# A change to a kernel

A Trainium2 kernel in raw Bass. Each change is traced through the code before it is run; then its result is given, and at the end why.

## The inputs

From the reference program:

~~~python
kernel_name = 'mk_xattn_ffn_d2_seqx_r8_d462a8'
~~~

The reference program's inputs, by name, type and shape:

~~~text
x: float32 [16, 128, 128]
ctx_1024: float32 [16, 128, 128]
L0_xattn_WQ: float32 [128, 128]
L0_xattn_WK: float32 [128, 128]
L0_xattn_WV: float32 [128, 128]
L0_xattn_WO: float32 [128, 128]
L0_xattn_bO: float32 [128]
L0_ffn_rw1: float32 [128, 128]
L0_ffn_rb1: float32 [128]
L0_ffn_rw2: float32 [128, 8]
L0_ffn_rb2: float32 [8]
L0_ffn_ew1: float32 [8, 128, 256]
L0_ffn_eb1: float32 [8, 256]
L0_ffn_ew2: float32 [8, 256, 128]
L0_ffn_eb2: float32 [8, 128]
L1_xattn_Wq: float32 [128, 128]
L1_xattn_bq: float32 [128]
L1_xattn_Wk: float32 [128, 128]
L1_xattn_bk: float32 [128]
L1_xattn_Wv: float32 [128, 128]
L1_xattn_bv: float32 [128]
L1_xattn_Wo: float32 [128, 128]
L1_xattn_bo: float32 [128]
L1_ffn_sim_matrix: float32 [128, 16]
L1_ffn_gates: float32 [16]
L1_ffn_q_proj: float32 [16, 128, 128]
L1_ffn_k_proj: float32 [16, 128, 128]
L1_ffn_v_proj: float32 [16, 128, 128]
L1_ffn_o_proj: float32 [16, 128, 128]
~~~

## The kernel

This version passes the check below. Parts that the changes do not touch are left out, as marked.

~~~python
import concourse.bass as bass
from concourse import mybir
from contextlib import ExitStack
import numpy as np
F32, F32R, BF16, U32 = mybir.dt.float32, mybir.dt.float32r, mybir.dt.bfloat16, mybir.dt.uint32
ALU = mybir.AluOpType
ACT = mybir.ActivationFunctionType
AX = mybir.AxisListType
B, S, D = 16, 128, 128
H, HD = 16, 8
KD = 4
QUADS, PER = 4, 4
# ... lines 13 to 15 left out
HC = H0 // 128
E1 = 16
G, GT = 4, 4
GW = GT * S
# ... lines 20 to 23 left out
def r2(ap):
    return ap.bitcast(F32)
class Core:
    def __init__(self, nc, ctx):
        self.nc, self.ctx, self.phases = nc, ctx, 0
        self.bank = [ctx.enter_context(nc.psum_tensor(f"bank{i}", [128, 512], F32)) for i in range(8)]
        self.rooms, self.ew_place, self.proj_place = ExitStack(), ExitStack(), ExitStack()
        self.x = self.sb("x_res", [128, B, D])
    def sb(self, name, shape, dt=F32):
        return self.ctx.enter_context(self.nc.sbuf_tensor(name, shape, dt))
# ... lines 34 to 36 left out
    def at(self, stack, name, shape, dt=F32):
        return stack.enter_context(self.nc.sbuf_tensor(f"{name}_{self.phases}", shape, dt))
# ... lines 39 to 49 left out
def chain(eng, sem):
    count = [0]
    def link(ins):
        count[0] += 1
        ins.then_inc(sem, 1)
        eng.wait_ge(sem, count[0])
    return link
PASSED = []
def stand(eng, sem, value):
    eng.wait_ge(sem, value)
    eng.sem_inc(PASSED[-1], 1)
def setup(nc, k, a):
    sb, sem = k.sb, k.sem
# ... lines 63 to 65 left out
    k.mask1 = sb("mask1", [128, S])
    k.mask_qk = sb("mask_qk", [128, PER, S], BF16)
    k.ones = sb("ones", [128, 128])
    k.iota = sb("iota", [128, E1])
# ... lines 70 to 75 stand in the diff
    loads = [(k.x[:], a["x"]), (k.ident[:], a["c_ident"]), (k.mask1[:], a["c_mask"]),
             (k.iota[:], a["c_iota"]), (k.rope[:], a["c_rope"])]
    for n in range(2):
        k.wq.append(sb(f"wq{n}", [128, 128]))
# ... lines 80 to 82 left out
    k.bq = sb("bq", [128, 128])
    k.bkv = sb("bkv", [128, 256])
    k.sim = sb("sim", [128, E1])
    k.gates = sb("gates", [128, E1])
# ... lines 87 to 96 left out
    k.sig = sb("sig", [128, E1])
# ... lines 98 to 119 left out
    s_load, s_pool, s_c, s_z = sem("setup_load"), sem("setup_pool"), sem("setup_dve"), sem("zeroed")
    with nc.Block() as block:
        @block.sync
        def _(sp):
            for dst, src in loads:
                sp.dma_start(dst, src).then_inc(s_load, 16)
            sp.wait_ge(s_load, 16 * len(loads))
            for group, done in zip(later, k.weights_in):
                for dst, src in group:
                    sp.dma_start(dst, src).then_inc(done, 16)
        @block.gpsimd
        def _(pool):
# ... lines 132 to 141 stand in the diff
            dve.tensor_copy(k.mask_qk[:], k.mask1[:].unsqueeze(1).broadcast_to([128, PER, S])).then_inc(s_c, 1)
            dve.wait_ge(s_c, 3)
def zero_pads(pool, k, done):
    for n in range(2):
        pool.memset(r2(k.kpad[n][:]), 0.0).then_inc(done, 1)
        pool.memset(r2(k.qpad[n][:]), 0.0).then_inc(done, 1)
        pool.memset(k.vaug[n][:], 0.0).then_inc(done, 1)
    pool.wait_ge(done, 6)
    for n in range(2):
# ... lines 151 to 160 stand in the diff
    k.qpad = [sb(f"qpad{n}", [128, H, SLOTS], F32R) for n in range(2)]
    k.kexp = [sb(f"kexp{n}", [128, QUADS, PER, S], F32R) for n in range(2)]
    k.q2exp = [sb(f"q2exp{n}", [128, QUADS, PER, S], F32R) for n in range(2)]
    k.vaug = [sb(f"vaug{n}", [128, H, SLOTS]) for n in range(2)]
    k.ctxc = sb("ctxc", [128, 2, S])
    k.qraw = sb("qraw", [128, 2, D])
    k.kvraw = sb("kvraw", [128, 2, 2 * D])
# ... lines 168 to 184 left out
    sb = k.room()
    k.tn, k.tT = sb("t", [128, B, D]), sb("tT", [128, B, S])
    k.stat16, k.mv16, k.rstd16 = sb("stat16", [128, B, 6]), sb("mv16", [128, B, 2]), sb("rstd16", [128, B])
    k.wT, k.wpad = sb("wT", [128, B * S], F32R), sb("wpad", [128, B, 128], F32R)
    k.lg, k.ex, k.sel, k.tmp, k.best = (sb(s, [128, B, E1]) for s in ("logits", "ex", "chosen", "tmp", "best"))
# ... lines 190 to 192 left out
    k.yT = sb("yT", [128, GW])
# ... lines 194 to 200 left out
        k.th, k.tl = sb("tT_high", [128, B, S], F32R), sb("tT_low", [128, B, S], F32R)
        k.silu = sb("router_silu", [128, G, GW])
def attention(nc, k, a, n):
    rope = n == 1
    if n:
        attention_room(k)
        s_z = k.sem("zeroed_again")
        with nc.Block() as block:
            @block.gpsimd
            def _(pool):
# ... lines 211 to 218 stand in the diff
    (xn_r, kv_r, kvc_r, xt_r, xtc_r, q_r, qc_r, kpad_r, ktr_r, kd_r, qpad_r, qtr_r, q1_r, vaug_r,
     s_r, max_r, slot_r, rez_r, q2tr_r, q2_r, st_r, exp_r, prob_r, pv_r, pvc_r, otr_r, on_r, ot_r, otc_r, op_r,
     res_r, var_r, rstd_r, kspin_r, khi_r, qspin_r, qhi_r, den_r, slot0_r, stat_r, bias_r, bo_r, qbias_r) = map(sem, (
        "xn", "kv", "kv_copied", "xT", "xT_copied", "q", "q_copied", "kpad", "k_turned", "kd",
        "qpad", "q_turned", "q1", "vaug", "scores", "max", "slots", "rezeroed", "q2_turned", "q2",
        "scoresT", "exp", "probs", "pv", "pv_copied", "pv_turned", "o", "oT", "oT_copied", "outproj",
        "residual", "var", "rstd", "k_spun", "k_high", "q_spun", "q_high", "den", "slot0", "stat", "k_bias", "x_bias", "q_bias"))
    kexp_r = [sem(f"kexp{m}") for m in range(2)]
    ctx_in = [sem(f"ctx_in{m}") for m in range(2)]
    q2exp_r = [sem(f"q2exp{m}") for m in range(2)]
    if n:
        prob_r = exp_r
    def early(b, by=2):
        return isinstance(b, int) and b < by
# ... lines 233 to 240 left out
    def isin(b):
        return not isinstance(b, int) or 0 <= b < B
    with nc.Block() as block:
        @block.sync
        def _(sp):
            def load_ctx(b, par):
                if not early(b):
                    stand(sp, kv_r, b - 1)
                sp.dma_start(k.ctxc[:, par, :], ctxT[:, bass.ds(b * S, S)]).then_inc(ctx_in[par], 16)
            def apart(dst, src, done):
                for j in range(PER):
                    rows = slice(SLOTS * j, SLOTS * (j + 1))
                    sp.dma_start(r2(dst[rows, :, j, :]), r2(src[rows, :, :])).then_inc(done, 16)
            def step(b, m):
                par, p, pp = m % 2, b + 1, 1 - m % 2
                if isin(b + 2):
                    load_ctx(b + 2, par)
                if isin(p):
                    stand(sp, kd_r, p + 1)
                    if not early(p):
                        sp.wait_ge(s_r, QUADS * (p - 1))
                    apart(k.kexp[pp], k.kd[(m + 1) % KD], kexp_r[pp])
                if isin(b):
                    stand(sp, q2_r, b + 1)
                    if not early(b):
                        sp.wait_ge(st_r, QUADS * (b - 1))
                    apart(k.q2exp[par], k.q2[par], q2exp_r[par])
            load_ctx(0, 0)
            steps(sp, step)
        @block.gpsimd
        def _(pool):
            def step(b, m):
                par, p, pp, s = m % 2, b + 1, 1 - m % 2, b - 1
                if isin(p + 1):
                    rstd(pool, k, p + 1, par, var_r, rstd_r)
# ... lines 276 to 291 stand in the diff
                    heads = lambda t: t.rearrange("p (h d) -> p h d", d=HD)
                    v = heads(k.kvraw[:, par, D:2 * D])
                    if rope:
                        pool.tensor_tensor(k.vaug[par][:, :, 0:HD], v, heads(k.bkv[:, D:2 * D]), ALU.add).then_inc(vaug_r, 1)
                    else:
# ... lines 297 to 302 stand in the diff
                        pool.affine_select(out=k.pt[q][:], in_=k.pt[q][:], compare_op=ALU.is_ge, fill=0.0, base=0,
                                           pattern=[[0, PER], [1, S]], channel_multiplier=-1).then_inc(prob_r, 1)
            rstd(pool, k, 0, 0, var_r, rstd_r)
            steps(pool, step)
        @block.scalar
        def _(act):
            def exps(s, quads):
                for q in quads:
                    act.wait_ge(st_r, QUADS * s + q + 1)
                    if not early(s, 1):
                        act.wait_ge(pv_r, QUADS * (s - 1) + q + 1)
                    act.activation(k.pt[q][:], ST[q % 2][:], ACT.Exp, scale=SCALE).then_inc(exp_r, 1)
            def step(b, m):
                par, p, pp, s, t = m % 2, b + 1, 1 - m % 2, b - 1, b - 2
                if isin(p):
                    act.wait_ge(kv_r, p + 1)
                    act.wait_ge(xt_r, p + 1)
                    if not early(p):
                        act.wait_ge(kpad_r, 2 * (p - 1))
                        act.wait_ge(vaug_r, p - 1)
                    act.activation(k.kvraw[:, pp, :], IN[:, 0:256], ACT.Copy).then_inc(kvc_r, 1)
                    if not early(p):
                        act.wait_ge(q_r, p - 1)
                    act.activation(k.xnT[:, pp, :], IN[:, 384:512], ACT.Copy).then_inc(xtc_r, 1)
                if isin(t):
                    act.wait_ge(pv_r, QUADS * (t + 1))
                    if not early(t):
                        act.wait_ge(otr_r, t - 1)
                    act.activation(k.pve[:, par, :], PV[:], ACT.Copy).then_inc(pvc_r, 1)
# ... lines 332 to 343 left out
                if isin(t):
# ... lines 345 to 347 left out
                    act.activation(k.ot[:, par, :], IN[:, 0:128], ACT.Copy).then_inc(otc_r, 1)
                if isin(s):
                    exps(s, (2, 3))
                if isin(b):
# ... lines 352 to 354 left out
                    act.activation(k.q2[par][:], TK[:], ACT.Copy).then_inc(q2_r, 1)
                if isin(p):
                    act.wait_ge(qtr_r, p + 1)
                    if not early(p):
                        act.wait_ge(s_r, QUADS * (p - 1))
                    act.activation(k.q1[pp][:], TQ[:], ACT.Copy).then_inc(q1_r, 1)
            steps(act, step)
        @block.vector
        def _(dve):
            def maxima(b, par, quads):
                for q in quads:
                    dve.wait_ge(s_r, QUADS * b + q + 1)
                    dve.tensor_reduce(k.negm[:, par, PER * q:PER * q + PER],
                                      SC[q % 2][:].rearrange("p (h s) -> p h s", s=S), AX.X, ALU.max,
                                      negate=True).then_inc(max_r, 1)
            def step(b, m):
# ... lines 371 to 376 stand in the diff
                    dve.wait_ge(otr_r, t + 1)
                    pv = TQ[:].rearrange("p (h d) -> p h d", d=SLOTS)
                    dve.reciprocal(k.rden[:, par, :], pv[:, :, HD]).then_inc(den_r, 1)
                    dve.wait_ge(den_r, t + 1)
                    if not early(t):
                        dve.wait_ge(ot_r, t - 1)
                    dve.tensor_tensor(k.on[:, par, :].rearrange("p (h d) -> p h d", d=HD), pv[:, :, 0:HD],
                                      k.rden[:, par, :].unsqueeze(2).broadcast_to([128, H, HD]), ALU.mult).then_inc(on_r, 1)
                if isin(b):
                    maxima(b, par, (2, 3))
                    dve.wait_ge(max_r, QUADS * (b + 1))
                    dve.wait_ge(qtr_r, b + 1)
                    slot = k.qpad[par][:, :, NEGMAX:NEGMAX + 2]
                    dve.tensor_copy(slot[:, :, 0], k.negm[:, par, :]).then_inc(slot0_r, 1)
# ... lines 391 to 406 stand in the diff
                    dve.wait_ge(op_r, t + 1)
                    dve.wait_ge(bo_r, t + 1)
                    xt = tile_of(k.x, t)
                    dve.tensor_tensor(xt, IN[:, 128:256], xt, ALU.add).then_inc(res_r, 1)
# ... lines 411 to 413 left out
        def _(pe):
            def step(b, m):
                par, p, pp, s, t = m % 2, b + 1, 1 - m % 2, b - 1, b - 2
                def pass1(quads):
                    for q in quads:
                        if not early(QUADS * b + q):
                            pe.wait_ge(max_r, QUADS * b + q - 1)
# ... lines 421 to 425 left out
                def pass2(quads):
                    for q in quads:
                        if not early(QUADS * s + q):
                            pe.wait_ge(exp_r, QUADS * s + q - 1)
                        pe.matmul(ST[q % 2][:], k.kd[(m - 1) % KD][:, q, :], k.q2exp[pp][:, q, :, :], start=True,
                                  stop=True).then_inc(st_r, 1)
                if isin(p):
                    pe.wait_ge(ctx_in[pp], 8 * (p - pp) + 16)
                    if not early(p, 1):
                        pe.wait_ge(qc_r, p)
# ... lines 436 to 475 left out
                if isin(t):
                    pe.wait_ge(on_r, t + 1)
                    if isin(p):
                        pe.wait_ge(qc_r, p + 1)
# ... lines 480 to 494 left out
                if isin(p):
                    pe.wait_ge(qpad_r, 2 * (p + 1))
                    if isin(t):
                        pe.wait_ge(on_r, t + 1)
                    turn(pe, TQ, k.qpad[pp], k.identr, qtr_r)
            steps(pe, step)
def turn(pe, bank, pad, identr, done):
    for q in range(QUADS):
        mm = pe.matmul(bank[:, q * S:q * S + S], pad[:, PER * q:PER * q + PER, :], identr[:], start=True, stop=True)
    mm.then_inc(done, 1)
def split(eng, pad, src, hi, lo, first, count, done):
    s3 = src.rearrange("p (h d) -> p h d", d=HD)
    at = lambda n: pad[:, :, n * HD:n * HD + HD]
    eng.tensor_copy(at(hi[0]), s3).then_inc(first, 1)
    stand(eng, first, count + 1)
    eng.tensor_copy(at(hi[1]), r2(at(hi[0]))).then_inc(done, 1)
    eng.tensor_tensor(at(lo), s3, r2(at(hi[0])), ALU.subtract).then_inc(done, 1)
def spin(eng, k, src, which, sem, count):
    t1, t2 = k.rt[:, which, 0, :], k.rt[:, which, 1, :]
    v = lambda x: x.rearrange("p (h d) -> p h d", d=HD)
    half = HD // 2
    cos = k.rope[:, 0:1, :].broadcast_to([128, H, HD])
    sin = k.rope[:, 1:2, :]
    eng.tensor_tensor(v(t1), v(src), cos, ALU.mult).then_inc(sem, 1)
    eng.tensor_tensor(v(t2)[:, :, 0:half], v(src)[:, :, half:HD], sin[:, :, 0:half].broadcast_to([128, H, half]),
                      ALU.mult).then_inc(sem, 1)
    eng.tensor_tensor(v(t2)[:, :, half:HD], v(src)[:, :, 0:half], sin[:, :, half:HD].broadcast_to([128, H, half]),
                      ALU.mult).then_inc(sem, 1)
    eng.wait_ge(sem, count + 3)
    eng.tensor_tensor(t1, t1, t2, ALU.add).then_inc(sem, 1)
    stand(eng, sem, count + 4)
    return t1
def tile_of(t, b):
    return t[:, b, :] if isinstance(b, int) else t[:, bass.ds(b, 1), :].rearrange("p a d -> p (a d)")
def rstd(pool, k, b, par, var_r, rstd_r):
    stand(pool, var_r, b + 1)
    pool.tensor_scalar(k.rstd[:, par, :], k.mv[:, par, 1:2], EPS, None, ALU.add).then_inc(rstd_r, 1)
# ... lines 532 to 537 left out
def normed(dve, k, b, par, out, rstd_r, xn_r, used, used_at):
# ... lines 539 to 541 left out
    dve.tensor_scalar(out, tile_of(k.x, b), k.mv[:, par, 0:1], k.rstd[:, par, :],
                      ALU.subtract, ALU.mult).then_inc(xn_r, 1)
# ... lines 544 to 546 left out
def after(eng, sem, value):
    if not (isinstance(value, int) and value <= 0):
        eng.wait_ge(sem, value)
def halves(k, n):
    return list(zip(k.p1[0:3], k.p1h, k.p1l)) if n else [(k.ew1, k.ew1h, k.ew1l), (k.ew2, k.ew2h, k.ew2l)]
def route(nc, k, n):
# ... lines 553 to 555 left out
     for_exp, exped, wpad_r, turned, out_r, high_r, low_r, sel_r, sq_r, n2_r, n2c_r, sn_r, gate_r) = map(sem, (
        "stat", "mv", "rstd", "pool_chain", "dve_chain", "t", "x_plus_t", "tT", "tT_out", "tT_high", "tT_low",
        "router_up", "router_silu", "logits", "row_norm", "wpad_zero", "for_exp", "exped", "wpad", "w_turned", "wT",
        "w_high", "w_low", "selectors", "sim_squared", "sim_norm2", "sim_norm2_out", "sim_normed", "gate_exp"))
    E = E1 if n else E0
    TR, HR, LG = k.bank[0:4], k.bank[4:6], k.bank[6]
    group = lambda t, g: t[:, g * GT:(g + 1) * GT, :]
    flat = lambda t: t.rearrange("p t s -> p (t s)")
# ... lines 564 to 566 left out
    weights = halves(k, n)
    with nc.Block() as block:
        @block.gpsimd
        def _(pool):
            link = chain(pool, pchain_r)
            pool.memset(r2(k.wpad[:]), 0.0).then_inc(pad_r, 1)
            rows = lambda first: k.ident[:, first:first + E].unsqueeze(2).broadcast_to([128, E, 128])
            pool.wait_ge(pad_r, 1)
            SEL = k.sel1 if n else k.sel0
            pool.tensor_tensor(SEL[:], rows(0), rows(E), ALU.add).then_inc(sel_r, 1)
            pool.wait_ge(sel_r, 1)
            pool.wait_ge(mv_r, B)
            var = k.mv16[:, :, 1]
            link(pool.tensor_scalar(k.rstd16[:], var, EPS, None, ALU.add))
            pool.tensor_tensor(k.rstd16[:], k.rstd16[:], k.mhalf[:], ALU.pow).then_inc(rstd_r, 1)
            pool.wait_ge(rstd_r, 1)
            if n:
                r = k.rn[:, 0, :]
                link(pool.tensor_tensor(r, k.rstd16[:], k.rstd16[:], ALU.mult))
                link(pool.tensor_tensor(r, r, var, ALU.mult))
                link(pool.tensor_scalar(r, r, float(D), TINY, ALU.mult, ALU.max))
                pool.tensor_tensor(r, r, k.mhalf[:], ALU.pow).then_inc(rn_r, 1)
                pool.wait_ge(n2c_r, 1)
                link(pool.tensor_tensor(k.nrm[:, 1, :], k.nrm[:, 0, :], k.mhalf[:, 0:E1], ALU.pow))
                pool.tensor_tensor(k.sn[:], k.sim[:], k.nrm[:, 1, :], ALU.mult).then_inc(sn_r, 1)
            for g in range(G):
                if n == 0:
                    pool.wait_ge(t_r, GT * (g + 1))
                    pool.tensor_tensor(group(k.x, g), group(k.x, g), group(k.tn, g), ALU.add).then_inc(kept_r, 1)
# ... lines 596 to 605 stand in the diff
            for b in range(B):
                dve.wait_ge(stat_r, b + 1)
                dve.bn_aggr(k.mv16[:, b, :], k.stat16[:, b, :]).then_inc(mv_r, 1)
            dve.wait_ge(mv_r, B)
            dve.wait_ge(rstd_r, 1)
# ... lines 611 to 621 stand in the diff
                dve.tensor_scalar(k.nrm[:, 0, :], LG[:, 0:E1], TINY, None, ALU.max).then_inc(n2c_r, 1)
                dve.wait_ge(gate_r, 1)
                link(dve.tensor_scalar(k.sig[:], k.sig[:], 1.0, None, ALU.add))
                link(dve.reciprocal(k.sig[:], k.sig[:]))
# ... lines 626 to 637 left out
            for place in range(2):
                at, first = k.top[:, place, :], k.top[:, 2, :]
# ... lines 640 to 656 left out
            dve.tensor_tensor(ex, lg, wide(top), ALU.subtract).then_inc(for_exp, 1)
            dve.wait_ge(exped, 1)
            link(dve.tensor_tensor(ex, ex, sel, ALU.mult))
            link(dve.tensor_reduce(k.rn[:, 1, :], ex, AX.X, ALU.add))
            link(dve.reciprocal(k.rn[:, 1, :], k.rn[:, 1, :]))
            link(dve.tensor_tensor(ex, ex, wide(k.rn[:, 1, :]), ALU.mult))
# ... lines 663 to 689 stand in the diff
        def _(pe):
            def logits(g):
                for t in range(GT):
                    b = g * GT + t
                    rows = k.silu[:, g, t * S:(t + 1) * S] if n == 0 else k.tT[:, b, :]
                    pe.wait_ge(hrc_r if n == 0 else ttc_r, g + 1)
                    if n:
                        pe.wait_ge(sn_r, 1)
                    pe.matmul(LG[:, b * E:(b + 1) * E], rows, k.sn[:] if n else k.rw2[:], start=True, stop=True)\
                      .then_inc(lg_r, 1)
            if n:
                pe.wait_ge(sq_r, 1)
                pe.matmul(LG[:, 0:E1], k.ones[:], k.sq[:], start=True, stop=True).then_inc(n2_r, 1)
            for g in range(G):
                for t in range(GT):
# ... lines 705 to 718 stand in the diff
                pe.wait_ge(th_r, G)
            for g in range(G):
                for t in range(GT):
# ... lines 722 to 728 stand in the diff
    pe.matmul(out, wh, xh, start=first, stop=False)
    pe.matmul(out, wl, xh, start=False, stop=False)
    return pe.matmul(out, wh, xl, start=False, stop=last)
def experts0(nc, k):
    sem = lambda s: k.sem(f"X0_{s}")
    WB, U, Y, T = k.bank[0:2], k.bank[2:4], k.bank[4], k.bank[5]
    wb_r, u_r, silu_r, hw_r, high_r, low_r, down_r, y_r, yc_r, yt_r, res_r = map(sem, (
        "wB", "up", "silu", "weighted", "high", "low", "down", "y", "y_copied", "yT", "residual"))
    N = E0 * HC
    LAG, Z = 4, 4
# ... lines 739 to 743 left out
    with nc.Block() as block:
        def low(eng, v):
            eng.tensor_tensor(k.zl[v % Z][:], k.hw[v % 2][:], r2(k.zh[v % Z][:]), ALU.subtract).then_inc(low_r, 1)
        @block.gpsimd
        def _(pool):
            with pool.Fori(0, G) as g:
                for v in range(N):
                    u = g * N + v
                    pool.wait_ge(high_r, u + 1)
                    low(pool, v)
        @block.vector
        def _(dve):
            def body(g):
                for v in range(N):
                    u = g * N + v
                    if v == LAG + 4 and not (isinstance(g, int) and g == 0):
                        dve.wait_ge(yt_r, g)
                        xg = k.x[:, bass.ds((g - 1) * GT, GT), :]
                        dve.tensor_tensor(xg, T[:].rearrange("p (t d) -> p t d", d=D), xg, ALU.add).then_inc(res_r, 1)
                    if isinstance(g, int) and g == G:
                        continue
                    e, c = v // HC, v % HC
                    if c == 0:
                        after(dve, wb_r, g * E0 + e + 1)
                    after(dve, silu_r, u + 1)
                    after(dve, low_r, u - 1)
                    dve.tensor_tensor(k.hw[c][:], k.hs[c][:], WB[e % 2][:], ALU.mult).then_inc(hw_r, 1)
            groups(dve, body)
        @block.scalar
        def _(act):
            def body(g):
                def high(u, v):
                    if isinstance(g, int) and u < 0:
                        return
                    act.wait_ge(hw_r, u + 1)
                    after(act, down_r, u + 1 - Z)
# ... lines 780 to 785 stand in the diff
                        after(act, hw_r, u - 1)
# ... lines 787 to 795 stand in the diff
            def body(g):
                first, end = isinstance(g, int) and g == 0, isinstance(g, int) and g == G
                def down(v, u):
                    e, c = v // HC, v % HC
                    if v == 0:
                        if not first:
# ... lines 802 to 804 left out
                    three(pe, Y[:], (k.ew2h[:, e, c, :], k.ew2l[:, e, c, :]), (k.zh[v % Z][:], k.zl[v % Z][:]),
                          False, v == N - 1).then_inc(down_r, 1)
                for v in range(N):
                    u = g * N + v
                    e, c = v // HC, v % HC
                    if not end:
# ... lines 811 to 815 left out
                        at = slice(c * 128, (c + 1) * 128)
# ... lines 817 to 819 left out
                    if v < LAG and not first:
                        down(N - LAG + v, u - LAG)
                        if v == LAG - 1:
                            pe.wait_ge(down_r, g * N)
                            pe.sem_inc(y_r, 1)
                    if v >= LAG and not end:
                        down(v - LAG, u - LAG)
                    if v == LAG + 2 and not first:
                        pe.wait_ge(yc_r, g)
# ... lines 829 to 833 left out
def experts1(nc, k, a):
    sem = lambda s: k.sem(f"X1_{s}")
    QKV, WB, A, M, O = k.bank[0:3], k.bank[3:5], k.bank[5], k.bank[6], k.bank[7]
    (wb_r, z_r, high_r, low_r, used_r, qkvc_r, qkv_r, owb_r, oz_r, oused_r, s_r, max_r, nms_r, exp_r, sum_r, p_r,
     pt_r, ptc_r, vn_r, vnc_r, o_r, oc_r, oT_r, oTc_r, out_r, put_r, sent_r) = map(sem, (
        "qkv_wB", "qkv_z", "qkv_high", "qkv_low", "qkv_used", "qkv_copied", "qkv", "o_wB", "o_z", "o_used", "scores",
# ... lines 840 to 846 stand in the diff
            with sp.Fori(0, G) as g:
                stand(sp, put_r, g + 1)
                sp.dma_start(a["out"][:, bass.ds(g * GT, GT), :], k.x[:, bass.ds(g * GT, GT), :]).then_inc(sent_r, 16)
            sp.wait_ge(sent_r, 16 * G)
        @block.gpsimd
        def _(pool):
            with pool.Fori(0, G) as g:
                for e in range(N):
                    pool.wait_ge(high_r, g * N + e + 1)
                    pool.tensor_tensor(k.zl[e % Z][:], k.hw[e % 2][:], r2(k.zh[e % Z][:]), ALU.subtract).then_inc(low_r, 1)
        @block.vector
        def _(dve):
            def add(g):
                dve.wait_ge(out_r, g + 1)
                xg = k.x[:, bass.ds(g * GT, GT), :]
                dve.tensor_tensor(xg, A[:].rearrange("p (t d) -> p t d", d=D), xg, ALU.add).then_inc(put_r, 1)
            def attend(g, stage):
                if stage == 0:
# ... lines 865 to 868 left out
                    dve.tensor_scalar(k.nm4[:, 0:GT], k.nm4[:, 0:GT], SCALE1, None, ALU.mult).then_inc(nms_r, 1)
                if stage == 1:
                    dve.wait_ge(exp_r, GT * (g + 1))
                    dve.reciprocal(k.nm4[:, 2 * GT:3 * GT], k.nm4[:, GT:2 * GT]).then_inc(sum_r, 1)
                    dve.wait_ge(sum_r, g + 1)
                    p3 = k.probs[:].rearrange("p (t s) -> p t s", s=S)
                    dve.tensor_tensor(p3, p3, k.nm4[:, 2 * GT:3 * GT].unsqueeze(2).broadcast_to([128, GT, S]), ALU.mult)\
                       .then_inc(p_r, 1)
                if stage == 2:
                    dve.wait_ge(o_r, g + 1)
# ... lines 879 to 896 stand in the diff
                    v = (g - 1) * N + e
# ... lines 898 to 908 stand in the diff
            def attend(g, stage):
                if stage == 0:
                    act.wait_ge(vn_r, g + 1)
                    act.activation(k.vt[:], M[:], ACT.Copy).then_inc(vnc_r, 1)
                if stage == 1:
                    act.wait_ge(nms_r, g + 1)
                    for t in range(GT):
                        act.activation(k.probs[:, t * S:t * S + S], A[:, t * S:t * S + S], ACT.Exp, scale=SCALE1,
                                       bias=k.nm4[:, t:t + 1], accum_out=k.nm4[:, GT + t:GT + t + 1]).then_inc(exp_r, 1)
                if stage == 2:
                    act.wait_ge(pt_r, g + 1)
                    act.activation(k.pT[:], M[:], ACT.Copy).then_inc(ptc_r, 1)
            def out(g):
                act.wait_ge(oT_r, g + 1)
# ... lines 923 to 948 stand in the diff
            tile = lambda x, t: x[:, t * S:t * S + S]
# ... lines 950 to 956 stand in the diff
                    pe.wait_ge(qkvc_r, 3 * (g + 1))
                    after(pe, put_r, g)
                    for t in range(GT):
                        mm = pe.matmul(tile(A, t), tile(k.qkv[0], t), tile(k.qkv[1], t), start=True, stop=True)
                    mm.then_inc(s_r, 1)
                    for t in range(GT):
# ... lines 963 to 975 left out
            def out(g):
                pe.wait_ge(oTc_r, g + 1)
                for t in range(GT):
# ... lines 979 to 1032 stand in the diff
    with nc.Block() as block:
        @block.sync
        def _(sp):
            for done, count in zip(k.weights_in, k.weight_loads):
                sp.wait_ge(done, 16 * count)
            sp.dma_start(a["out"], k.x[:]).then_inc(s_out, 16)
            sp.wait_ge(s_out, 16)
# ... lines 1040 to 1091 left out
~~~

## The check

Each version is built for the chip and then run in the instruction-level simulator with its race detector on. The run must end, and the outputs must be finite and agree with the reference within bounds. A version can fail by a data race, a semaphore race, a deadlock, NaN or inf, wrong values, a read of memory that it has not written, or a refusal by the build. The simulator fills memory that was never written with NaN and refuses most reads of bytes that still belong to an earlier tile.

## Change 1, to the kernel above

~~~diff
--- before.py
+++ after.py
@@ -70,6 +70,7 @@
     k.sel0 = sb("sel0", [128, E0, 128], F32R)
     k.sel1 = sb("sel1", [128, E1, 128], F32R)
     k.mhalf = sb("mhalf", [128, B])
+    k.zero = sb("zero", [128, QUADS])
     k.rope = sb("rope", [128, 2, HD])
     k.wq, k.wkv, k.wo, k.bo = [], [], [], []
     everywhere = lambda name: a[name].partition_broadcast(128)
@@ -132,10 +133,11 @@
             zero_pads(pool, k, s_z)
             pool.memset(k.ones[:], 1.0).then_inc(s_pool, 1)
             pool.memset(k.mhalf[:], -0.5).then_inc(s_pool, 1)
-            pool.wait_ge(s_pool, 2)
+            pool.memset(k.zero[:], 0.0).then_inc(s_pool, 1)
+            pool.wait_ge(s_pool, 3)
         @block.vector
         def _(dve):
-            zero_apart(dve, k)
+            zero_apart(dve, k.kexp + k.q2exp)
             dve.wait_ge(s_load, 16 * len(loads))
             dve.tensor_copy(k.identr[:], k.ident[:]).then_inc(s_c, 1)
             dve.tensor_copy(k.identb[:], k.ident[:]).then_inc(s_c, 1)
@@ -151,10 +153,9 @@
         pool.memset(r2(k.kpad[n][:, :, NEGMAX:NEGMAX + 2]), 1.0).then_inc(done, 1)
         pool.memset(k.vaug[n][:, :, HD], 1.0).then_inc(done, 1)
     pool.wait_ge(done, 10)
-def zero_apart(dve, k):
-    for n in range(2):
-        dve.memset(r2(k.kexp[n][:]), 0.0)
-        dve.memset(r2(k.q2exp[n][:]), 0.0)
+def zero_apart(dve, which):
+    for apart in which:
+        dve.memset(r2(apart[:]), 0.0)
 def attention_room(k):
     sb = k.room()
     k.kpad = [sb(f"kpad{n}", [128, H, SLOTS], F32R) for n in range(2)]
@@ -211,8 +212,12 @@
                 zero_pads(pool, k, s_z)
             @block.vector
             def _(dve):
-                zero_apart(dve, k)
+                zero_apart(dve, k.kexp)
                 dve.wait_ge(k.weights_in[0], 16 * k.weight_loads[0])
+            @block.scalar
+            def _(act):
+                for apart in k.q2exp:
+                    act.activation(apart[:], k.zero[:].unsqueeze(2).broadcast_to([128, QUADS, PER * S]), ACT.Copy)
     ctxT = a["ctxT"]
     IN, TK, TQ, SC, ST, PV = k.bank[0], k.bank[1], k.bank[2], k.bank[3:5], k.bank[5:7], k.bank[7]
     sem = lambda s: k.sem(f"L{n}_{s}")
@@ -276,16 +281,6 @@
                 if isin(s):
                     stand(pool, q2tr_r, s + 1)
                     pool.memset(r2(k.qpad[pp][:, :, NEGMAX:NEGMAX + 2]), 0.0).then_inc(rez_r, 1)
-                if isin(p):
-                    if not early(p):
-                        stand(pool, ktr_r, p - 1)
-                    stand(pool, kvc_r, p + 1)
-                    src = k.kvraw[:, pp, 0:D]
-                    if rope:
-                        pool.tensor_tensor(src, src, k.bkv[:, 0:D], ALU.add).then_inc(bias_r, 1)
-                        pool.wait_ge(bias_r, p + 1)
-                        src = spin(pool, k, src, 0, kspin_r, 4 * p)
-                    split(pool, k.kpad[pp], src, (0, 2), 1, khi_r, p, kpad_r)
                 if isin(b):
                     if not early(b):
                         stand(pool, pv_r, QUADS * (b - 1))
@@ -297,6 +292,16 @@
                         pool.tensor_copy(k.vaug[par][:, :, 0:HD], v).then_inc(vaug_r, 1)
                     pool.wait_ge(xn_r, b + 1)
                     pool.tensor_tensor(tile_of(k.x, b), tile_of(k.x, b), k.bo[n][:], ALU.add).then_inc(bo_r, 1)
+                if isin(p):
+                    stand(pool, qc_r, p + 1)
+                    if isin(s):
+                        stand(pool, rez_r, s + 1)
+                    src = k.qraw[:, pp, :]
+                    if rope:
+                        pool.tensor_tensor(src, src, k.bq[:], ALU.add).then_inc(qbias_r, 1)
+                        pool.wait_ge(qbias_r, p + 1)
+                        src = spin(pool, k, src, 1, qspin_r, 4 * p)
+                    split(pool, k.qpad[pp], src, (0, 1), 2, qhi_r, p, qpad_r)
                 if isin(s) and n == 0:
                     for q in range(QUADS):
                         stand(pool, exp_r, QUADS * s + q + 1)
@@ -371,6 +376,16 @@
                 par, p, pp, t = m % 2, b + 1, 1 - m % 2, b - 2
                 if isin(p + 1):
                     moments(dve, k, p + 1, par, stat_r, var_r)
+                if isin(p):
+                    if not early(p):
+                        dve.wait_ge(ktr_r, p - 1)
+                    dve.wait_ge(kvc_r, p + 1)
+                    src = k.kvraw[:, pp, 0:D]
+                    if rope:
+                        dve.tensor_tensor(src, src, k.bkv[:, 0:D], ALU.add).then_inc(bias_r, 1)
+                        dve.wait_ge(bias_r, p + 1)
+                        src = spin(dve, k, src, 0, kspin_r, 4 * p)
+                    split(dve, k.kpad[pp], src, (0, 2), 1, khi_r, p, kpad_r)
                 if isin(b):
                     maxima(b, par, (0, 1))
                 if isin(t):
@@ -391,16 +406,6 @@
                     dve.wait_ge(slot0_r, b + 1)
                     dve.tensor_tensor(slot[:, :, 1], k.negm[:, par, :], r2(slot[:, :, 0]), ALU.subtract)\
                        .then_inc(slot_r, 1)
-                if isin(p):
-                    dve.wait_ge(qc_r, p + 1)
-                    if not early(p):
-                        dve.wait_ge(rez_r, p - 1)
-                    src = k.qraw[:, pp, :]
-                    if rope:
-                        dve.tensor_tensor(src, src, k.bq[:], ALU.add).then_inc(qbias_r, 1)
-                        dve.wait_ge(qbias_r, p + 1)
-                        src = spin(dve, k, src, 1, qspin_r, 4 * p)
-                    split(dve, k.qpad[pp], src, (0, 1), 2, qhi_r, p, qpad_r)
                 if isin(p + 1):
                     normed(dve, k, p + 1, par, k.xn[:, par, :], rstd_r, xn_r, xt_r, b + 1)
                 if isin(t):
@@ -596,10 +601,18 @@
             for i, (whole, high, low) in enumerate(weights):
                 pool.wait_ge(high_r, i + 1)
                 pool.tensor_tensor(low[:], whole[:], r2(high[:]), ALU.subtract).then_inc(low_r, 1)
+            if n == 0:
+                for g in range(G):
+                    pool.wait_ge(th_r, g + 1)
+                    pool.tensor_tensor(group(k.tl, g), group(k.tT, g), r2(group(k.th, g)), ALU.subtract).then_inc(tl_r, 1)
         @block.vector
         def _(dve):
             if n:
                 dve.wait_ge(k.weights_in[0], 16 * k.weight_loads[0])
+            @block.scalar
+            def _(act):
+                for apart in k.q2exp:
+                    act.activation(apart[:], k.zero[:].unsqueeze(2).broadcast_to([128, QUADS, PER * S]), ACT.Copy)
                 dve.tensor_tensor(k.sq[:], k.sim[:], k.sim[:], ALU.mult).then_inc(sq_r, 1)
             for b in range(B):
                 dve.bn_stats(k.stat16[:, b, :], k.x[:, b, :]).then_inc(stat_r, 1)
@@ -611,11 +624,6 @@
             for b in range(B):
                 dve.tensor_scalar(k.tn[:, b, :], k.x[:, b, :], k.mv16[:, b, 0:1], k.rstd16[:, b:b + 1],
                                   ALU.subtract, ALU.mult).then_inc(t_r, 1)
-            if n == 0:
-                for g in range(G):
-                    dve.wait_ge(ttc_r, g + 1)
-                    dve.wait_ge(th_r, g + 1)
-                    dve.tensor_tensor(group(k.tl, g), group(k.tT, g), r2(group(k.th, g)), ALU.subtract).then_inc(tl_r, 1)
             link = chain(dve, chain_r)
             if n:
                 dve.wait_ge(n2_r, 1)
@@ -663,27 +671,29 @@
             dve.wait_ge(pad_r, 1)
             link(dve.tensor_copy(k.wpad[:, :, 0:E], ex))
             dve.tensor_tensor(k.wpad[:, :, E:2 * E], ex, r2(k.wpad[:, :, 0:E]), ALU.subtract).then_inc(wpad_r, 1)
+            for g in range(1, G, 2):
+                dve.wait_ge(turned, g + 1)
+                dve.tensor_copy(k.wT[:, g * GW:(g + 1) * GW], TR[g][:]).then_inc(out_r, 1)
         @block.scalar
         def _(act):
             act.wait_ge(k.weights_in[n], 16 * k.weight_loads[n])
+            for whole, high, _ in weights:
+                act.activation(high[:], whole[:], ACT.Copy).then_inc(high_r, 1)
+            if n:
+                act.wait_ge(sq_r, 1)
+                act.activation(k.sig[:], k.gates[:], ACT.Exp, scale=-1.0).then_inc(gate_r, 1)
+            for g in range(G):
+                act.wait_ge(tt_r, GT * (g + 1))
+                act.activation(flat(group(k.tT, g)), TR[g][:], ACT.Copy).then_inc(ttc_r, 1)
             if n == 0:
                 for g in range(G):
-                    act.wait_ge(tt_r, GT * (g + 1))
-                    act.activation(flat(group(k.tT, g)), TR[g][:], ACT.Copy).then_inc(ttc_r, 1)
-                    act.activation(flat(group(k.th, g)), TR[g][:], ACT.Copy).then_inc(th_r, 1)
                     act.wait_ge(hr_r, g + 1)
                     act.activation(k.silu[:, g, :], HR[g % 2][:], ACT.Silu, bias=k.rb1[:]).then_inc(hrc_r, 1)
-            else:
-                act.wait_ge(sq_r, 1)
-                act.activation(k.sig[:], k.gates[:], ACT.Exp, scale=-1.0).then_inc(gate_r, 1)
                 for g in range(G):
-                    act.wait_ge(tt_r, GT * (g + 1))
-                    act.activation(flat(group(k.tT, g)), TR[g][:], ACT.Copy).then_inc(ttc_r, 1)
-            for whole, high, _ in weights:
-                act.activation(high[:], whole[:], ACT.Copy).then_inc(high_r, 1)
+                    act.activation(flat(group(k.th, g)), TR[g][:], ACT.Copy).then_inc(th_r, 1)
             act.wait_ge(for_exp, 1)
             act.activation(ex, ex, ACT.Exp).then_inc(exped, 1)
-            for g in range(G):
+            for g in range(0, G, 2):
                 act.wait_ge(turned, g + 1)
                 act.activation(k.wT[:, g * GW:(g + 1) * GW], TR[g][:], ACT.Copy).then_inc(out_r, 1)
         @block.tensor
@@ -705,14 +715,13 @@
                     b = g * GT + t
                     pe.wait_ge(t_r, b + 1)
                     pe.transpose(TR[g][:, t * S:t * S + S], k.tn[:, b, :], k.ident[:]).then_inc(tt_r, 1)
-                if g and n:
-                    logits(g - 1)
+            for g in range(G):
                 if n == 0:
                     pe.wait_ge(ttc_r, g + 1)
                     after(pe, hrc_r, g - 1)
                     pe.matmul(HR[g % 2][:], k.rw1[:], flat(group(k.tT, g)), start=True, stop=True).then_inc(hr_r, 1)
-                    if g:
-                        logits(g - 1)
+                if g:
+                    logits(g - 1)
             logits(G - 1)
             pe.wait_ge(wpad_r, 1)
             if n == 0:
@@ -722,7 +731,7 @@
                     mm = pe.matmul(TR[g][:, t * S:t * S + S], k.wpad[:, g * GT + t, :], k.identr[:],
                                    start=True, stop=True)
                 mm.then_inc(turned, 1)
-ATTEND_PE, ATTEND_DVE, ATTEND_ACT = (3, 8, 11), (6, 9, 13), (6, 7, 10)
+ATTEND_PE, ATTEND_DVE, ATTEND_ACT = (3, 9, 12), (6, 10, 14), (6, 8, 11)
 OUT_PE, OUT_AT, ADD_AT = 1, 1, 2
 def three(pe, out, w, x, first, last):
     (wh, wl), (xh, xl) = w, x
@@ -780,6 +789,9 @@
                     act.activation(k.zh[v % Z][:], k.hw[v % 2][:], ACT.Copy).then_inc(high_r, 1)
                 for v in range(N):
                     u = g * N + v
+                    if v == LAG and not (isinstance(g, int) and g == 0):
+                        act.wait_ge(y_r, g)
+                        act.activation(k.yT[:], Y[:], ACT.Copy).then_inc(yc_r, 1)
                     if not (isinstance(g, int) and g == G):
                         e, c = v // HC, v % HC
                         after(act, u_r, u + 1)
@@ -787,9 +799,6 @@
                         act.activation(k.hs[c][:], U[c][:], ACT.Silu, bias=k.eb1[:, e, c:c + 1]).then_inc(silu_r, 1)
                     if not (isinstance(g, int) and g == G and v):
                         high(u - 1, (v - 1) % N)
-                    if v == LAG and not (isinstance(g, int) and g == 0):
-                        act.wait_ge(y_r, g)
-                        act.activation(k.yT[:], Y[:], ACT.Copy).then_inc(yc_r, 1)
             groups(act, body)
         @block.tensor
         def _(pe):
@@ -840,7 +849,6 @@
         "max", "neg_max", "exp", "sum", "probs", "probsT", "probsT_copied", "v_turned", "v_copied", "o", "o_copied",
         "outT", "outT_copied", "out", "out_put", "sent"))
     N, Z = E1, 4
-    known = lambda g, value: isinstance(g, int) and g == value
     with nc.Block() as block:
         @block.sync
         def _(sp):
@@ -879,18 +887,18 @@
                     dve.tensor_copy(k.oT[:], A[:]).then_inc(oc_r, 1)
             def body(g):
                 for e in range(N):
-                    if not known(g, G):
+                    if g != G:
                         v = g * N + e
                         dve.wait_ge(wb_r, v + 1)
                         after(dve, low_r, v - 1)
                         src = k.tT[:, bass.ds(g * GT, GT), :].rearrange("p t s -> p (t s)")
                         dve.tensor_tensor(k.hw[e % 2][:], src, WB[e % 2][:], ALU.mult).then_inc(z_r, 1)
-                    if not known(g, 0):
-                        if e == ADD_AT and not known(g, 1):
+                    if g != 0:
+                        if e == ADD_AT and g != 1:
                             add(g - 2)
                         if e in ATTEND_DVE:
                             attend(g - 1, ATTEND_DVE.index(e))
-                if known(g, 0):
+                if g == 0:
                     return
                 dve.wait_ge(oc_r, g)
                 for e in range(N):
@@ -898,11 +906,8 @@
                     dve.wait_ge(owb_r, v + 1)
                     after(dve, oused_r, v - 1)
                     dve.tensor_tensor(k.hs[e % 2][:], k.oT[:], WB[e % 2][:], ALU.mult).then_inc(oz_r, 1)
-            body(0)
-            body(1)
-            with dve.Fori(2, G) as g:
+            for g in range(G + 1):
                 body(g)
-            body(G)
             add(G - 1)
         @block.scalar
         def _(act):
@@ -923,26 +928,23 @@
                 act.activation(k.yT[:], O[:], ACT.Copy).then_inc(oTc_r, 1)
             def body(g):
                 for e in range(N):
-                    if not known(g, G):
+                    if g != G:
                         v = g * N + e
                         act.wait_ge(z_r, v + 1)
                         after(act, used_r, v + 1 - Z)
                         act.activation(k.zh[e % Z][:], k.hw[e % 2][:], ACT.Copy).then_inc(high_r, 1)
-                    if not known(g, 0):
-                        if e == OUT_AT and not known(g, 1):
+                    if g != 0:
+                        if e == OUT_AT and g != 1:
                             out(g - 2)
                         if e in ATTEND_ACT:
                             attend(g - 1, ATTEND_ACT.index(e))
-                if not known(g, G):
+                if g != G:
                     act.wait_ge(qkv_r, g + 1)
                     after(act, o_r, g)
                     for n in range(3):
                         act.activation(k.qkv[n][:], QKV[n][:], ACT.Copy).then_inc(qkvc_r, 1)
-            body(0)
-            body(1)
-            with act.Fori(2, G) as g:
+            for g in range(G + 1):
                 body(g)
-            body(G)
             out(G - 1)
         @block.tensor
         def _(pe):
@@ -950,7 +952,8 @@
             def weights(bank, e, g, done):
                 pe.matmul(bank[:], k.sel1[:, e, :], k.wT[:, bass.ds(g * GW, GW)], start=True, stop=True).then_inc(done, 1)
             def qkv_weights(g, e):
-                after(pe, z_r, g * N + e - 1)
+                if e >= 2 or g < 2:
+                    after(pe, z_r, g * N + e - 1)
                 weights(WB[e % 2], e, g, wb_r)
             def attend(g, stage):
                 if stage == 0:
@@ -979,54 +982,59 @@
                     mm = pe.transpose(tile(A, t), tile(k.yT, t), k.ident[:])
                 mm.then_inc(out_r, 1)
             def body(g):
-                if not known(g, G):
-                    if not known(g, 0) and not known(g, 1):
-                        pe.wait_ge(oz_r, (g - 1) * N)
-                    qkv_weights(g, 0)
-                    qkv_weights(g, 1)
+                def o_weights(e):
+                    if e >= 2:
+                        pe.wait_ge(oz_r, (g - 1) * N + e - 1)
+                    elif g != G:
+                        pe.wait_ge(z_r, g * N + N - 1 + e)
+                    else:
+                        pe.wait_ge(oz_r, (g - 1) * N - 1 + e)
+                    weights(WB[e % 2], e, g - 1, owb_r)
+                if g != G:
+                    if g < 2:
+                        qkv_weights(g, 0)
+                        qkv_weights(g, 1)
                     after(pe, qkvc_r, 3 * g)
                 for e in range(N):
-                    if not known(g, G):
+                    if g != G:
                         v = g * N + e
                         if e + 2 < N:
                             qkv_weights(g, e + 2)
+                        elif g != 0:
+                            o_weights(e + 2 - N)
                         pe.wait_ge(high_r, v + 1)
                         pe.wait_ge(low_r, v + 1)
                         for bank, high, low in zip(QKV, k.p1h, k.p1l):
                             mm = three(pe, bank[:], (high[:, e, :], low[:, e, :]), (k.zh[e % Z][:], k.zl[e % Z][:]),
                                        e == 0, e == N - 1)
                         mm.then_inc(used_r, 1)
-                    if not known(g, 0):
-                        if e == OUT_PE and not known(g, 1):
+                    if g != 0:
+                        if e == OUT_PE and g != 1:
                             out(g - 2)
                         if e in ATTEND_PE:
                             attend(g - 1, ATTEND_PE.index(e))
-                if not known(g, G):
+                if g != G:
                     pe.wait_ge(used_r, g * N + N)
                     pe.sem_inc(qkv_r, 1)
-                if known(g, 0):
+                if g == 0:
                     return
-                if not known(g, G):
-                    pe.wait_ge(z_r, g * N + N)
-                def o_weights(e):
-                    after(pe, oz_r, (g - 1) * N + e - 1)
-                    weights(WB[e % 2], e, g - 1, owb_r)
-                o_weights(0)
-                o_weights(1)
+                if g == G:
+                    o_weights(0)
+                    o_weights(1)
                 after(pe, oTc_r, g - 1)
                 for e in range(N):
                     v = (g - 1) * N + e
                     if e + 2 < N:
                         o_weights(e + 2)
+                    elif g + 1 < G:
+                        pe.wait_ge(oz_r, v + 1)
+                        qkv_weights(g + 1, e + 2 - N)
                     pe.wait_ge(oz_r, v + 1)
                     pe.matmul(O[:], k.p1[3][:, e, :], k.hs[e % 2][:], start=e == 0, stop=e == N - 1).then_inc(oused_r, 1)
                 pe.wait_ge(oused_r, g * N)
                 pe.sem_inc(oT_r, 1)
-            body(0)
-            body(1)
-            with pe.Fori(2, G) as g:
+            for g in range(G + 1):
                 body(g)
-            body(G)
             out(G - 1)
 def store(nc, k, a):
     s_out = k.sem("out")
~~~

### Trace

1. The diff, in order.
   - Setup adds `k.zero` [128, 4], with a Pool memset and `s_pool` 2 to 3. `zero_apart` takes a list.
   - The attention room's zeroing for n = 1 moves `q2exp` to ScalarE.
   - In the attention loop, the K split (`kpad`, `kpad_r`) moves from Pool to DVE, and the Q split (`qpad`, `qpad_r`) from DVE to Pool.
   - `route`: `tl` moves to Pool. A nested `@block.scalar` appears inside the vector body. ScalarE's order changes, odd `wT` copies go to DVE, and PE splits its loop.
   - `experts0`: the `yT` copy comes earlier in the trip.
   - `experts1`: `known` goes, the runtime loops of DVE, ScalarE and PE are unrolled, and the WB prefetch crosses phases (`wb_r`, `owb_r`, `z_r`, `oz_r`).

2. Who writes `k.zero`? `pool.memset(k.zero[:], 0.0).then_inc(s_pool, 1)`, and `pool.wait_ge(s_pool, 3)` holds Pool inside setup's Block until it lands. Its first use is in a later Block. The ACTIVATE reads 4 × 512 = 2048 elements and writes 4 × 4 × 128 = 2048. The shapes differ in rank, as in `act.activation(k.pt[q][:], ST[q % 2][:], ...)`, where the counts match likewise. Both operands are in SBUF, which ScalarE may access. Closed.

3. Attention, K side on DVE. At p = 2, `dve.wait_ge(ktr_r, 1)` protects `kpad[0]` and `dve.wait_ge(kvc_r, 3)` covers `kvraw`. `split` then waits on `first` before reading the high part. `spin` uses `rt[:, 0]` for K and `rt[:, 1]` for Q, so the two engines use different scratch. No overlap here.

4. Attention, Q side on Pool. At b = 1, p = 2 and s = 0, both p and s have parity 0. `memset(qpad[0] slots)` increments `rez_r` to 1, `stand(pool, rez_r, s + 1)` waits for it, and then the split writes `qpad[0]`. PE's `turn` waits `qpad_r` at 2(p + 1) = 6, which comes after both. The release of the old `qpad[0]` contents comes through `q2tr_r`. PE's lines between 436 and 475 are left out, so the full wait cycle cannot be formed. The printed waits show no cycle.

5. `route`, the vector body after the change reads:
   `if n: dve.wait_ge(k.weights_in[0], ...)`
   `@block.scalar`
   `def _(act): for apart in k.q2exp: act.activation(apart[:], k.zero...)`
   followed at the inner indent by `dve.tensor_tensor(k.sq[:], k.sim[:], k.sim[:], ALU.mult).then_inc(sq_r, 1)`.
   So the square is now in the nested scalar function and is no longer under `if n`. A second `@block.scalar` for the same Block follows with the usual body. The same text appears in the attention hunk after an identical `dve.wait_ge(k.weights_in[0], ...)` line, where it belongs.

6. Which bytes does `k.q2exp` name during `route`? `attention_room` begins `sb = k.room()` and allocates `kexp`, `q2exp` and the rest. The routing room also has `sb = k.room()` and allocates `tn`, `tT`, `wT`, `wpad` and more. The class keeps `self.rooms` as an ExitStack, and attention for n = 1 calls `attention_room(k)` again and re-zeros its pads. That is consistent with rooms taking each other's place. The body of `room` is left out. If it closes the old stack, `q2exp` (8 KiB per partition each, 16 KiB in all) lies over routing buffers: `tn` alone is 16 × 128 × 4 = 8 KiB, `tT` 8 KiB, `wT` 8 KiB, `wpad` 8 KiB.

7. Is the zeroing ordered with those buffers' users? The ACTIVATEs have no `then_inc` and no wait ahead of them in the nested function. Pool at the same time starts `pool.memset(r2(k.wpad[:]), 0.0).then_inc(pad_r, 1)`. DVE writes `tn` after `rstd_r`, PE reads `tn` after `t_r`, and none of those semaphores counts the ACTIVATEs. The Trainium skill's architecture page says that engines run in parallel and synchronise only through semaphores. So two engines write the same bytes with nothing between them, wherever the old `q2exp` range meets `wpad`. The question of step 6 ends as a conflict.

8. The square for n = 0. If DVE runs it from the nested function, it now reads `k.sim` without the wait on `weights_in[0]`, since the `if n` covers only the wait. `later` DMAs fill the weights on the SP queue. Which group holds `sim` is left out, but the old code needed `weights_in[0]` before reading it. At n = 0 no printed DVE wait on `weights_in[0]` precedes this read. For n = 1 the wait stands before it in the vector stream only if the nested function's DVE instruction stays in that stream.

9. How Block treats a second scalar body, nested in a vector one, is not shown. It might refuse it, or lose one body. If the square were lost, `act.wait_ge(sq_r, 1)` and `pe.wait_ge(sq_r, 1)` at n = 1 would hang. That is a rival outcome and rests on unknown builder behaviour.

10. Remaining `route` changes. ScalarE writes `tT` for all g, PE waits `ttc_r` g + 1, then Silu follows `hr_r`, with `after(pe, hrc_r, g - 1)` guarding HR[g % 2]. `th` reads TR after that, and PE's `pe.wait_ge(th_r, G)` stands before TR is reused. Pool's `tl` waits `th_r` g + 1, issued after the `tT` copy on ScalarE's strict FIFO. Odd `wT` slices on DVE and even on ScalarE are disjoint, each after `turned`. These close.

11. `experts1`, WB hand-over. At g = 1, e = 14, `o_weights(0)` waits `z_r` 16 + 15 = 31, which counts the read of WB[0] for e = 14. At e = 15, `o_weights(1)` waits 32. In the output loop of g = 1, e = 14 waits `oz_r` 15 and then loads `qkv_weights(2, 0)` into WB[0], whose last reader is that same oz number 15. At e = 15 it waits 16 for WB[1]. For g = 4, `o_weights(0)` waits `oz_r` 47 and `o_weights(1)` 48, the end of group 2. Every bank reuse follows its reader.

12. `experts0`: `yT` is copied after `y_r` g, ahead of `high`. PE increments `y_r` at v = 3, using `zh` and `zl` that ScalarE has already produced by then. The waits are satisfiable.

13. Weighing. The nested scalar body in `route` writes a previous room's tensors with no semaphore, and it takes the `sim` read out from under `if n`. The first is an unordered access, met in the first routing phase. A refusal or a hang depends on unseen Block code and ranks below. The forecast is a data race in `route` at n = 0.

Verdict before the run: it fails with a data race (chance of passing: 4 in 100).

### Result

The version failed with a data race.

~~~text
RaceCondition: Single-core race (core 0)
WRITE(q2exp0_1) without proper synchronization with prior op WRITE(wpad_3) which is Pool instruction #211, but this WRITE is only synchronized with Pool instructions through #210.
Prior Instruction I-3089 :  PL Memset out=[dt.float32@wpad_3_set:[[2048, 128], [1, 2048]]] mode=Const constant=0  update:S[R0_wpad_zero]++1
Current Instruction I-3122 : ACT Activation out=[dt.float32r@q2exp0_1_set:[[2048, 128], [1, 2048]]] in=[dt.float32@zero_set:[[4, 128], [1, 4], [0, 512]], 0, 1, 0] func=ActivationFunctionType.Copy 
~~~

## Trying a fix

Steps 5 to 7 found it. The message's current instruction I-3122 is the stray ACTIVATE writing `q2exp0_1`; the prior I-3089 is Pool #211, the memset of `wpad_3`, with ordering reaching only #210. The nested scalar body must leave `route`, and `sq` must return under `if n`.

~~~diff
--- before.py
+++ after.py
@@ -610,8 +610,4 @@
             if n:
                 dve.wait_ge(k.weights_in[0], 16 * k.weight_loads[0])
-            @block.scalar
-            def _(act):
-                for apart in k.q2exp:
-                    act.activation(apart[:], k.zero[:].unsqueeze(2).broadcast_to([128, QUADS, PER * S]), ACT.Copy)
                 dve.tensor_tensor(k.sq[:], k.sim[:], k.sim[:], ALU.mult).then_inc(sq_r, 1)
             for b in range(B):
~~~

Without the stray body no instruction in `route` names `q2exp`, and `sq` again follows the `weights_in[0]` wait at n = 1 only. The intended zeroing in the second attention room stays. The patch adds no wait, count or space. The remaining risk is a fault the first one hid: the swapped K and Q splits beside left-out PE waits, or the unrolled `experts1`. Its printed bank hand-overs count out, so passing is likely. Chance of passing: 88 in 100.

The patched version passed the check.

The run confirms that removing the nested body clears the race; it was not run on a chip. The patch cures the fault: no ACTIVATE in `route` names `q2exp` any more, and `sq` is back under its wait. It adds no order and gives up no intended part, since the zeroing in the second attention room stays. The moved splits and the unrolled `experts1` passed together with it; no run tested them alone.

## Why change 1 failed

The rule that decides the case is the one in the message: two writes of the same bytes by different engines need ordering. Before the change, `route` held no instruction on the earlier room's `q2exp`, and its memset of `wpad` had no such partner. The square of `k.sim` stood under `if n`, behind its wait.

The Trainium skill's architecture page says that engines order only through semaphores, so the chip would not order these writes. Both write 0.0, so the named pair alone would not change a value; damage to other overlapped buffers was not run.

The trace in hindsight. The forecast was right. Step 7 decided it, with steps 5 and 6, and the message bears them out at n = 0.

One detail of step 12 is false: Pool, not ScalarE, writes `zl`, with `low(pool, v)` after `high_r`; this does not bear on the fault.

Step 6 rested on the left-out body of `room`; the message settles the overlap with `wpad`. Step 9 rested on unknown Block behaviour; the printed ACT instruction shows that the nested body was emitted. Step 4 leaves PE's left-out lines open; the patched version, which keeps the moved splits, ran to the end. The unguarded `k.sim` read of step 8 was not reported; whether DVE runs it from the nested body, and whether a load is still in flight there, was not run. The patched version does not have it.

To carry over. When a change adds a block after a line that occurs in several functions, check each place it landed: whether the tensors it names still own their bytes there, and which following line has slipped into the new body.
